# A change to a kernel

A Trainium2 kernel in raw Bass. Each change is traced through the code before it is run; then its result is given, and at the end why.

## The inputs

The reference program's inputs, by name, type and shape:

~~~text
L0_attn_dense: float32 [32, 256, 128]
L0_attn_adj_rows: int32 [16384]
L0_attn_adj_cols: int32 [16384]
L0_attn_adj_vals: float32 [16384]
L0_attn_wq: float32 [128, 32]
L0_attn_wk: float32 [128, 32]
L0_attn_wv_w: float32 [128, 128]
L0_attn_wv_b: float32 [128]
L0_attn_qkv_w: float32 [128, 1536]
L0_attn_out_w: float32 [512, 128]
L0_attn_out_b: float32 [128]
L0_attn_conv_w: float32 [8, 1, 33, 1]
L0_ffn_rhs: float32 [128, 128]
L1_attn_wq: float32 [128, 128]
L1_attn_bq: float32 [128]
L1_attn_wu: float32 [128, 128]
L1_attn_bu: float32 [128]
L1_ffn_router_w: float32 [128, 8]
L1_ffn_w0_kernel: float32 [8, 128, 688]
L1_ffn_w1_kernel: float32 [8, 128, 688]
L1_ffn_wo_kernel: float32 [8, 688, 128]
~~~

## The kernel

This version passes the check below. Parts that the changes do not touch are left out, as marked.

~~~python
from contextlib import ExitStack
import concourse.bass as bass
from concourse import mybir
F32 = mybir.dt.float32
BF16 = mybir.dt.bfloat16
I32 = mybir.dt.int32
ALU = mybir.AluOpType
ACT = mybir.ActivationFunctionType
AX = mybir.AxisListType
RMAX = bass.bass_isa.ReduceOp.max
RADD = bass.bass_isa.ReduceOp.add
P = 128
D = 128
NB, SEQ = 32, 256
TG = 8
NG = NB * SEQ // (TG * P)
# ... lines 17 to 19 left out
QMAX = 127.0
# ... lines 21 to 30 left out
E, CAP = 8, 256
HID = 688
HBLK = -(-HID // P)
# ... lines 34 to 36 left out
AH, AD = 16, 8
# ... lines 38 to 43 left out
PB = 8
NPC = TG * P // (PB * AB)
# ... lines 46 to 58 left out
class Chain:
    def __init__(self, eng, sem, base):
        self.eng, self.sem, self.base, self.k = eng, sem, base, 0
    def step(self, ins):
        ins.then_inc(self.sem, 1)
        self.k += 1
    def wait(self):
        self.eng.wait_ge(self.sem, self.base + self.k)
    def link(self, ins):
        self.step(ins)
        self.wait()
def build(nc, ins, out):
    ctx = ExitStack()
    with ctx:
        def sb(name, shape, dt=F32):
            return ctx.enter_context(nc.sbuf_tensor(name, shape, dt))
        S = Sems(lambda name: ctx.enter_context(nc.semaphore(name)))
# ... lines 76 to 79 left out
        PS = ctx.enter_context(nc.psum_tensor("PS", [P, 8, 512], F32))
        TR = PS[:, 0:2, :].rearrange("p a (t d) -> p (a t) d", d=P)
        H = PS[:, 2:6, :]
        Y = PS[:, 6:8, :]
        X = sb("X", [P, NG * TG, D])
# ... lines 85 to 88 left out
        xn = sb("xn", [P, TG, D])
        xnT = sb("xnT", [P, TG * P])
        tmp = sb("tmp", [P, TG, D])
        ident = sb("ident", [P, P])
# ... lines 93 to 101 left out
        wv = sb("wv", [P, D])
        wvb = sb("wvb", [P, D])
        qrhs = sb("qrhs", [P, D], BF16)
# ... lines 105 to 111 left out
        alpha = sb("alpha", [P, 2])
# ... lines 113 to 126 left out
        amax, qscale, qinv = [carve_small((TG,)) for _ in range(3)]
# ... lines 128 to 132 left out
        slot = carve_small((2, TG))
# ... lines 134 to 142 left out
            def take(self, shape, dt=F32):
                n = 1
                for v in shape:
                    n *= v
                words = n if dt != BF16 else (n + 1) // 2
                a = AR[:, self.at:self.at + words]
                self.at += words
                assert self.at <= ARENA, self.at
                if dt != F32:
                    a = a.bitcast(dt)
                if len(shape) == 2:
                    a = a.rearrange("p (a b) -> p a b", a=shape[0])
                if len(shape) == 3:
                    a = a.rearrange("p (a b c) -> p a b c", a=shape[0], b=shape[1])
                return a
        ar = Arena(0)
# ... lines 159 to 163 left out
        hid = [ar.take((HBLK, CAP)) for _ in range(2)]
        gl = [ar.take((512,)) for _ in range(2)]
        osb = ar.take((AH, CT // 4))
        mx = [ar.take((2, PB)) for _ in range(2)]
        mrest, mmid = ar.take((P,)), ar.take((P,), BF16)
        MP = [ar.take((P,), BF16) for _ in range(2)]
        qTf = tmp[:, :, :].rearrange("p a b -> p (a b)")
        r1 = xn[:, :, :].rearrange("p a b -> p (a b)")
        xe = [ar.take((2, D)) for _ in range(2)]
        xeT = [ar.take((CAP,)) for _ in range(2)]
# ... lines 174 to 179 stand in the diff
        oh = ar.take((2, TG, E))
        m_end = ar.at
        ar = Arena(0)
        wqkv = ar.take((3 * HEADS * DH,))
        wout = ar.take((4, D))
        qE = ar.take((WQK,))
        kE = ar.take((WQK,))
        wob = ar.take((D,))
# ... lines 188 to 204 left out
        xq = ar.take((TG, D))
        ar.at = b_keep
# ... lines 207 to 231 left out
        QD = dram("QD", (NQ, 3, P, QT), BF16)
# ... lines 233 to 261 left out
        L_B = 2 * NG
        L_MAIN = L_B + 1
        def ln_dve(dve, l, g):
            ch = Chain(dve, S["ln_ch"], l * LN_CH)
            def stats(h):
                for t in range(h * TG // 2, (h + 1) * TG // 2):
                    ch.step(dve.bn_stats(st[:, t, :], X[:, g * TG + t, :]))
                if h == 0:
                    return
                ch.wait()
                ch.step(dve.tensor_tensor(lsum, st[:, :, 1], st[:, :, 4], ALU.add))
                ch.step(dve.tensor_tensor(ldif, st[:, :, 1], st[:, :, 4], ALU.subtract))
                ch.step(dve.tensor_tensor(lvs, st[:, :, 2], st[:, :, 5], ALU.add))
                ch.wait()
                ch.link(dve.scalar_tensor_tensor(lq, ldif, D / 4.0, ldif, ALU.mult, ALU.mult))
                dve.tensor_tensor(lvar, lq, lvs, ALU.add).then_inc(S["ln_var"], 1)
            def scale():
                dve.wait_ge(S["ln_std"], l + 1)
                ch.link(dve.reciprocal(lrstd, lstd))
                dve.scalar_tensor_tensor(lnmr, lsum, -0.5, lrstd, ALU.mult, ALU.mult).then_inc(S["ln_sc"], 1)
                assert ch.k == LN_CH
            return lambda: stats(0), lambda: stats(1), scale
        def ln_act(act, l, g, to=xn):
            def root():
                act.wait_ge(S["ln_var"], l + 1)
                act.activation(lstd, lvar, ACT.Sqrt, bias=epsc[:, 0:1], scale=1.0 / D).then_inc(S["ln_std"], 1)
            def rows(lo):
                if lo == 0:
                    hold(act, S["ln_sc"], l + 1)
                for t in range(lo, lo + 2):
                    act.activation(to[:, t, :], X[:, g * TG + t, :], ACT.Identity, bias=lnmr[:, t:t + 1],
# ... lines 293 to 301 stand in the diff
                    pe.wait_ge(S["ln_xn"], TG * (l + 1))
                else:
                    pe.wait_ge(S["xnT"], 2 * u + 1)
                for t in range(HT):
                    mm = pe.transpose(SIDE[:, t * P:(t + 1) * P], xn[:, h * HT + t, :], ident[:, :])
                mm.then_inc(S["trx"], 1)
            return [lambda h=h: half(h) for h in range(2)]
        def turn_act(act, u):
            def half(h):
                act.wait_ge(S["trx"], 2 * u + h + 1)
                act.copy(xnT[:, h * HT * P:(h + 1) * HT * P], SIDE).then_inc(S["xnT"], 1)
            return [lambda h=h: half(h) for h in range(2)]
# ... lines 314 to 320 stand in the diff
                ch.link(dve.tensor_reduce(amax, rows[:, :, :], AX.X, ALU.max, apply_absolute_value=True))
                ch.link(dve.tensor_scalar(qscale, amax, 1e-12, 1.0 / QMAX, ALU.max, ALU.mult))
                ch.link(dve.reciprocal(qinv, qscale))
                for t in range(TG):
                    dve.tensor_scalar(tmp[:, t, :], rows[:, t, :], qinv[:, t:t + 1], MAGIC, ALU.mult,
# ... lines 326 to 337 stand in the diff
                    dve.nop().then_inc(S["q_half"], 1)
                else:
                    xg = X[:, bass.ds(g * TG, TG), :]
# ... lines 341 to 353 stand in the diff
            def product(h):
                if h == 0:
                    pe.wait_ge(S["q_qT"], n + 1)
                else:
# ... lines 358 to 364 stand in the diff
        NLT = P // LSEG
        def ln2(g):
            return 2 * NG - 1 if isinstance(g, int) and g == NG - 1 else 2 * g + 2
        def lm_dve(dve, g):
            dve.wait_ge(S["lm_mm"], g + 1)
            dve.tensor_copy(mT[:, bass.ds(g * TG * NLT, TG * NLT)], Y[:, 1, 0:TG * NLT]).then_inc(S["lm_cp"], 1)
        def lm_pe(pe, g):
            pe.wait_ge(S["ln_xn"], TG * (ln2(g) + 1))
            pe.wait_ge(S["lm_cp"], LEAD + g)
            for t in range(TG):
# ... lines 375 to 400 stand in the diff
                act.wait_ge(S["e_u"], 2 * n + h + 1)
                for v in range(2):
                    i = act.activation(by_parity(sg, h, v), by_parity(sg, h, v), ACT.Tanh, scale=nalpha[:, v:v + 1])
                i.then_inc(S["e_sg"], 1)
            def square():
# ... lines 406 to 435 stand in the diff
        def route_dve(dve, tab, g, f):
            ch = Chain(dve, S["r_ch"], f * MR_CH)
            def shift():
                dve.wait_ge(S["r_lg"], f + 1)
                lp = SIDE[:, 0:TG * E].rearrange("p (t e) -> p t e", t=TG)
                ch.link(dve.tensor_reduce(mxl, lp, AX.X, ALU.max))
                dve.tensor_tensor(lg, lp, bc3(mxl), ALU.subtract).then_inc(S["r_sh"], 1)
# ... lines 443 to 487 left out
        def route_act(act, f):
            act.wait_ge(S["r_sh"], f + 1)
            act.activation(raw, lg, ACT.Exp).then_inc(S["r_ex"], 1)
        def route_pe(pe, u, f):
            def logits():
                pe.wait_ge(S["xnT"], 2 * u + 2)
# ... lines 494 to 497 left out
            def counts():
# ... lines 499 to 501 left out
                pe.matmul(SIDE[:, 2 * P:3 * P], onesb[:, :], ob, start=True, stop=True).then_inc(S["r_cum"], 1)
# ... lines 503 to 511 left out
        def scatter_pool(pool, p, g, before):
            tab = table(p, g)
            hold(pool, S["m_idx%d" % tab], filled(p, g))
            if before is not None:
                for b in range(2):
                    hold(pool, S["m_ld%d" % b], 16 * E // 2 * (before + 1))
            for k in range(2):
                for t in range(TG):
                    pool.indirect_dma_start(
                        XE[p], bass.IndirectOffsetOnAxis(ap=sidx[tab][:, k, t:t + 1], axis=0), xn[:, t, :], None,
                        bounds_check=E * CAP - 1, oob_is_err=False).then_inc(S["m_scatter%d" % p], 16)
        def gather_pool(pool, p, g, n, v):
# ... lines 524 to 539 stand in the diff
                            dve.wait_ge(S["c_ch"], 8 * v + t + 1)
                        i = dve.scalar_tensor_tensor(X[:, g * TG + t, :], yg[:, k, t, :], gate[table(p, g)][:, k, t:t + 1],
# ... lines 542 to 544 left out
                if lo == TG - 2:
                    i.then_inc(S["m_cmb"], 1)
                    dve.wait_ge(S["m_cmb"], v + 1)
                    dve.nop().then_inc(S["x_done"], 1)
            return [lambda lo=lo: part(lo) for lo in range(0, TG, 2)]
# ... lines 550 to 571 left out
        def experts_act(act, n, beside):
            def turned(e):
                act.wait_ge(S["m_xt"], E * n + e + 1)
                act.copy(xeT[e % 2], PS[:, 0, 0:CAP]).then_inc(S["m_xeT"], 1)
            def across(e):
# ... lines 577 to 579 left out
                act.copy(yT, Y[:, 0, 0:CAP]).then_inc(S["m_yt"], 1)
            def store(p, e):
                act.wait_ge(S["m_yu"], E * n + e + 1)
                act.wait_ge(S["m_st"], LEAD + 16 * (E * n + e))
                act.copy(ysb.rearrange("p a b -> p (a b)"), PS[:, 0, CAP:2 * CAP]).then_inc(S["m_ysb"], 1)
# ... lines 585 to 614 left out
        def experts_pe(pe, n, beside):
# ... lines 616 to 624 left out
            def second(e):
# ... lines 626 to 628 left out
                for b in range(HBLK):
                    rows = slice(0, P) if b + 1 < HBLK else T1
# ... lines 631 to 687 left out
        A_CH = 2 + NPC * 4 + 4
# ... lines 689 to 697 left out
        def afront_dve(dve, n, ch):
            dve.wait_ge(S["a_hi"], 2 * n + 2)
            ch.link(dve.tensor_tensor(by_quad(r1), by_quad(qTf), QP[:, :, 0, :], ALU.subtract))
            ch.link(dve.tensor_copy(QP[:, :, 1, :], by_quad(r1)))
            dve.tensor_tensor(QP[:, :, 2, :], by_quad(r1), QP[:, :, 1, :], ALU.subtract).then_inc(S["a_qp"], 1)
        def afront_act(act, n):
            def half(h):
                act.wait_ge(S["a_q"], 2 * n + h + 1)
                sl = slice(h * 512, (h + 1) * 512)
                act.activation(qTf[:, sl], SIDE, ACT.Identity, bias=bqp[:, 0:1])
                act.activation(QP[:, h * NQ // 2:(h + 1) * NQ // 2, 0, :], by_quad(SIDE), ACT.Identity,
                               bias=bqp[:, 0:1]).then_inc(S["a_hi"], 1)
            return lambda: half(0), lambda: half(1)
        def afront_pe(pe, n, u):
            def half(h):
                if h == 0:
                    pe.wait_ge(S["xnT"], 2 * u + 2)
                else:
                    pe.wait_ge(S["a_hi"], 2 * n + 1)
                for k in range(2):
                    at = h * 512 + k * CT
                    mm = pe.matmul(SIDE[:, k * CT:(k + 1) * CT], wqT[:, :],
                                   xnT[:, at:at + CT].rearrange("p (j x) -> p x j", j=4),
                                   start=True, stop=True)
                mm.then_inc(S["a_q"], 1)
            return lambda: half(0), lambda: half(1)
        def load_kq(sp, n, c):
            rows = QD[2 * c:2 * c + 2].rearrange("q a (d g) t -> (a d) q (g t)", g=AH)
# ... lines 726 to 742 left out
        def attend_dve(dve, n, ch, beside):
# ... lines 744 to 756 left out
            def parts(c):
# ... lines 758 to 765 left out
                dve.tensor_tensor(MP[c % 2][64:64 + R, :], mrest[0:R, :], mmid[0:R, :],
                                  ALU.subtract).then_inc(S["a_mp"], 1)
            def out(c, r):
# ... lines 769 to 771 left out
                dve.tensor_copy(osb[:, :, r * AB:(r + 1) * AB],
                                Y[:, r % 2, 0:256].rearrange("p (g t) -> p g t", g=AH)).then_inc(S["a_osb"], 1)
# ... lines 774 to 803 left out
        def attend_pe(pe, n, beside, stored=None):
# ... lines 805 to 823 left out
            def maxima(c):
# ... lines 825 to 827 left out
                pe.transpose(side_bank(c)[0:2 * PB, :], mx[c % 2].rearrange("p a b -> p (a b)"),
                             ident[:, :]).then_inc(S["a_mxT"], 1)
# ... lines 830 to 897 left out
        def atail_sp(sp, n):
            sp.wait_ge(S["a_od"], 64 * NC * (n + 1))
            sp.dma_start(nf, OD[0:AD].rearrange("d g t -> (d g) t")).then_inc(S["a_num"], 16)
            for d in range(AD):
                sp.dma_start(xnT[d * AH:(d + 1) * AH, :], OD[AD]).then_inc(S["a_num"], 16)
        def atail_dve(dve, n, g, ch):
            def divide(q):
# ... lines 905 to 908 left out
                dve.tensor_tensor(nf[:, sl], nf[:, sl], xnT[:, sl], ALU.mult).then_inc(S["a_on"], 1)
            def bias():
                xg = X[:, bass.ds(g * TG, TG), :]
                dve.tensor_tensor(xg, xg, bu[:, :].rearrange("p (o d) -> p o d", o=1).broadcast_to([P, TG, D]),
                                  ALU.add).then_inc(S["a_bu"], 1)
            def add(h):
                dve.wait_ge(S["a_bu"], n + 1)
                dve.wait_ge(S["a_y"], 2 * n + h + 1)
                xg = X[:, bass.ds(g * TG + h * HT, HT), :]
                dve.tensor_tensor(xg, xg, side_tiles(), ALU.add).then_inc(S["a_add"], 1)
                if h == 1:
                    dve.wait_ge(S["a_add"], 2 * n + 2)
                    dve.nop().then_inc(S["x_done"], 1)
            return [lambda q=q: divide(q) for q in range(4)] + [lambda: add(0), lambda: add(1), bias]
        def atail_pe(pe, n):
            def half(h):
                pe.wait_ge(S["a_on"], 4 * n + 2 * h + 2)
                if h == 1:
                    pe.wait_ge(S["a_add"], 2 * n + 1)
                for t in range(HT):
                    u = h * HT + t
                    mm = pe.matmul(SIDE[:, t * P:(t + 1) * P], nf[:, u * P:(u + 1) * P], wuT[:, :],
                                   start=True, stop=True)
                mm.then_inc(S["a_y"], 1)
            return lambda: half(0), lambda: half(1)
        def hold(eng, sem, v):
            eng.wait_ge(sem, v)
            eng.sem_inc(S["held"], 1)
# ... lines 937 to 983 left out
        def b_pe(pe):
            pe.wait_ge(S["ln_xn"], TG * (L_B + 1))
# ... lines 986 to 1002 left out
            pe.wait_ge(*B("qT", 1))
# ... lines 1004 to 1124 left out
        def b_act(act):
# ... lines 1126 to 1129 left out
            act.copy(dT0, PS[:, 0, 0:SEQ]).then_inc(B("dT")[0], 1)
            act.wait_ge(*B("qk", 1))
            act.mul(qT0.rearrange("p a b -> p (a b)"), H[:, 0:2, :].rearrange("p a b -> p (a b)"),
                    DH ** -0.5).then_inc(B("qT")[0], 1)
# ... lines 1134 to 1156 left out
            act.copy(XBT.rearrange("p a b -> p (a b)"), PS[:, 0, 0:2 * P]).then_inc(B("XBT")[0], 1)
            act.wait_ge(*B("a3t", 1))
            act.copy(at3T.rearrange("p a b -> p (a b)"), H[:, 0, :]).then_inc(B("a3T")[0], 1)
# ... lines 1160 to 1162 left out
            act.copy(at1T.rearrange("p a b -> p (a b)"), H[:, 0, :]).then_inc(B("a1T")[0], 1)
# ... lines 1164 to 1166 left out
            with act.Fori(0, PINV) as it:
                act.wait_ge(S["pv_p"], it + 1)
                act.copy(PTs.rearrange("p a b -> p (a b)"), H[:, 1, 0:2 * P]).then_inc(S["pv_pt"], 1)
# ... lines 1170 to 1172 left out
            act.copy(xg0[:, :, :].rearrange("p a b -> p (a b)"), Y[:, 0, 0:2 * P]).then_inc(S["xg0"], 1)
            act.wait_ge(*B("qe", 1))
            act.copy(qe0[0:WQK, :], H[0:WQK, 0, 0:SEQ]).then_inc(B("qe0")[0], 1)
            act.wait_ge(*B("nam", 1))
            act.activation(eal, araw, ACT.Exp, bias=nam, accum_out=esm).then_inc(B("eal")[0], 1)
            act.wait_ge(S["alpha"], 1)
# ... lines 1179 to 1222 left out
        def b_dve(dve):
# ... lines 1224 to 1233 left out
            dve.tensor_copy(v0, Y).then_inc(B("v0")[0], 1)
# ... lines 1235 to 1251 left out
            dve.tensor_tensor(s3, s3, bc(mx2, 64, LM), ALU.subtract).then_inc(B("sh")[0], 1)
# ... lines 1253 to 1305 left out
            with dve.Fori(0, PINV) as it:
                for a, (diag, ready, done) in enumerate(((7.0, "pv_p", "pv_u1"), (15.0, "pv_w", "pv_u2"),
                                                         (13.0, "pv_y", "pv_u3"))):
                    dve.wait_ge(S[ready], it + 1)
                    dve.scalar_tensor_tensor(U, ident2, diag, H[:, (0, 2, 3)[a], 0:2 * P].rearrange(
                        "p (a b) -> p a b", a=2), ALU.mult, ALU.subtract).then_inc(S[done], 1)
# ... lines 1312 to 1324 left out
            dve.tensor_tensor(enc0, xg0[:, :, :], xn[:, 0:2, :], ALU.add).then_inc(B("enc")[0], 1)
# ... lines 1326 to 1330 left out
            for u in range(2):
                dve.tensor_tensor_reduce(out=cacc[:, u, :], in0=Y[:, 1, u * SEQ:(u + 1) * SEQ], in1=Wadj[:, u, :],
# ... lines 1333 to 1335 left out
            ch.link(dve.tensor_reduce(am1, amx, AX.X, ALU.max))
            dve.tensor_scalar(nam, am1, -1.0, None, ALU.mult).then_inc(B("nam")[0], 1)
            dve.wait_ge(*B("ets", 1))
# ... lines 1339 to 1351 stand in the diff
            def has(self, d):
                return self.r is not None or 0 <= self.i + d < NG
            def g(self, d):
                return self.i + d if self.r is None else self.r + (self.i + d)
            def run(self, seq, kind, back=0):
                n = 0
                for j in range(FIRST, self.i - back + 1):
                    for name, d in seq:
                        if j == self.i - back and name == kind:
                            return n if self.r is None else self.r * len(seq) + n
                        n += 0 <= j + d < NG
            def heavy(self, kind, d):
                return self.run(EXPERTS, kind) if self.has(d) else None
        class Beside:
# ... lines 1366 to 1370 left out
            def put(self, *pairs):
                for slot, f in pairs:
                    self.at.setdefault(slot, []).append(f)
        FIRST_SCORES = [4 + 2 * b for b in range(PB + 2)]
        def hasten(R, heavy, light):
            if R.i != 0:
                return light
            for slot in sorted(light.at):
                heavy.put(*((slot * HP // NS, f) for f in light.at[slot]))
            return Beside()
# ... lines 1381 to 1389 stand in the diff
                return "m0" if R.r is not None or R.i < NG else "attention" if R.i == NG else "round before"
        NEXT = Round(NG + 1)
        def late(slot):
            return 7 + slot * 2 // 3
        def round_dve(dve):
            def r1(R):
                g = R.g(-2)
                ln = ln_dve(dve, L_MAIN + R.run(NORMS, "r1"), g)
                rt = route_dve(dve, table(1, g), g, R.run(ROUTES, "r1"))
                return [(0, lambda: hold(dve, S["x_done"], NG + R.run(UPDATES, "a", 1) + 1)),
                        (0, ln[0]), (1, ln[1]), (3, ln[2]), *zip((11, 14, 15, 16, 18, 19, 20, 21), rt)]
            def one(R):
# ... lines 1402 to 1404 left out
                if r1_beside(R) == "m0":
                    b.put(*r1(R))
                if R.has(-3):
                    cc = combine_dve(dve, 1, R.g(-3), R.run(SUMS, "c1"))
                    b.put((7, cc[0]), (8, cc[1]), (9, cc[2]), (10, cc[3]))
                n = R.g(-1) if R.has(-1) else None
# ... lines 1411 to 1436 stand in the diff
                attend_dve(dve, n, ch, b)
# ... lines 1438 to 1450 stand in the diff
                if n is not None:
                    assert ch.k == A_CH - 2
            rounds(dve, one)
        def round_act(act):
            def r1(R):
                g = R.g(-2)
                ln = ln_act(act, L_MAIN + R.run(NORMS, "r1"), g)
                tr = turn_act(act, R.run(TURNS, "r1"))
                return [(2, ln[0]), *zip((4, 4, 5, 5), ln[1:]), (7, tr[0]), (9, tr[1]),
                        (12, lambda: route_act(act, R.run(ROUTES, "r1")))]
            def one(R):
                if R.i == 0:
                    act.wait_ge(S["a_ones"], ONES)
# ... lines 1464 to 1488 stand in the diff
                experts_act(act, R.heavy("m0", 0), m0)
                n = R.g(-1) if R.has(-1) else None
                attend_act(act, n, b)
                b = Beside(1)
                if R.has(0):
                    g = R.g(0)
# ... lines 1495 to 1504 stand in the diff
                experts_act(act, R.heavy("m1", -2), b)
            rounds(act, one)
        def round_pe(pe):
            def r1(R):
                u = R.run(TURNS, "r1")
                tr = turn_pe(pe, L_MAIN + R.run(NORMS, "r1"), u)
                rt = route_pe(pe, u, R.run(ROUTES, "r1"))
                return [(6, tr[0]), (8, tr[1]), (10, rt[0]), (17, rt[1])]
            def one(R):
                b = Beside()
                if r1_beside(R) == "m0":
# ... lines 1516 to 1532 stand in the diff
                experts_pe(pe, R.heavy("m0", 0), m0)
                attend_pe(pe, n, b, E * R.run(EXPERTS, "m1"))
# ... lines 1535 to 1546 stand in the diff
                    b.put(*((late(slot), f) for slot, f in r1(NEXT)))
                experts_pe(pe, R.heavy("m1", -2), b)
# ... lines 1549 to 1554 stand in the diff
                    f = tile[k].rearrange("p g t -> p (g t)").bitcast(F32)
                    ch.link(pool.memset(f[32:64, :], 0.0))
# ... lines 1557 to 1559 left out
                ch.link(pool.memset(VA[k][:, :, :, AD:AD + 1], 1.0))
                ch.link(pool.memset(MP[k], 0.0))
# ... lines 1562 to 1581 stand in the diff
        def round_sp(sp):
            def one(R):
                b = Beside()
                if R.has(-3):
                    g = R.g(-3)
                    def store(g=g):
                        sp.wait_ge(S["x_done"], NG + R.run(UPDATES, "c1") + 1)
# ... lines 1589 to 1609 left out
        def _(sp):
# ... lines 1611 to 1627 left out
        def _(pool):
# ... lines 1629 to 1674 left out
            ch.step(pool.memset(xnT[:, 0:D], 0.0))
# ... lines 1676 to 1678 left out
            for p in range(2):
                pool.dma_start(XE[p].rearrange("(s p) d -> p s d", p=P),
                               xnT[:, 0:D].rearrange("p (s d) -> p s d", s=1).broadcast_to(
                                   [P, E * CAP // P, D])).then_inc(S["xe0"], 16)
            pool.wait_ge(S["flat"], 16 * nload)
# ... lines 1684 to 1690 stand in the diff
        def _(act):
            for o, i in flat:
                act.dma_start(o, i, allow_slow_non_contiguous=True).then_inc(S["flat"], 16)
            act.dma_start(tmp[:, 0, :], ins["L0_ffn_rhs"]).then_inc(S["rhs"], 16)
# ... lines 1695 to 1701 left out
            act.copy(wuT[:, :], TR[:, 1, :]).then_inc(S["w_cp"], 1)
# ... lines 1703 to 1730 left out
        def _(dve):
# ... lines 1732 to 1746 left out
            dve.tensor_copy(qrhs[:, :], Y[:, 0, 0:64].bitcast(BF16)).then_inc(S["r_cp"], 1)
            dve.tensor_copy(RS[:, :], Y[:, 1, 0:P]).then_inc(S["r_cp"], 1)
# ... lines 1749 to 1752 left out
            for part in ln_dve(dve, 0, 0):
                part()
            def first_dve(g):
# ... lines 1756 to 1762 stand in the diff
                    l1[0]()
                    l1[1]()
# ... lines 1765 to 1770 left out
                qq[1]()
# ... lines 1772 to 1789 left out
        def _(pe):
# ... lines 1791 to 1793 left out
            pe.transpose(TR[:, 0, :], tmp[:, 1, :], ident[:, :]).then_inc(S["w_tr"], 1)
            pe.wait_ge(S["w_pm"], 1)
            pe.transpose(TR[:, 1, :], tmp[:, 7, :], ident[:, :]).then_inc(S["w_tr"], 1)
            pe.transpose(TR[:, 2, :], tmp[:, 0, :], ident[:, :]).then_inc(S["w_tr"], 1)
            pe.wait_ge(S["r_q"], 1)
            pe.transpose(Y[:, 0, 0:64].bitcast(BF16), tmp[:, 4, 0:64].bitcast(BF16), identb[:, :])
            pe.matmul(Y[:, 1, 0:P], tmp[:, 6, :], tmp[:, 5, :], start=True, stop=True).then_inc(S["r_tr"], 1)
# ... lines 1801 to 1807 stand in the diff
                edges_pe(pe, g, 1, 3)
                qq[0]()
                qq[1]()
                edges_pe(pe, g, 3, 5)
                qq[2]()
                edges_pe(pe, g, 5, 16)
            first_pe(0)
            with pe.Fori(0, NG - 2) as i:
# ... lines 1816 to 1837 left out
~~~

## The check

Each version is built for the chip and then run in the instruction-level simulator with its race detector on. The run must end, and the outputs must be finite and agree with the reference within bounds. A version can fail by a data race, a semaphore race, a deadlock, NaN or inf, wrong values, a read of memory that it has not written, or a refusal by the build. The simulator fills memory that was never written with NaN and refuses most reads of bytes that still belong to an earlier tile.

## Change 1, to the kernel above

~~~diff
--- before.py
+++ after.py
@@ -174,6 +174,8 @@
         ysb = ar.take((2, D))
         yT = ar.take((CAP,))
         yg = ar.take((2, TG, D))
+        xn2 = ar.take((TG, D))
+        tmp2, xnT2 = yg[:, 0], yg[:, 1].rearrange("p t d -> p (t d)")
         ohb = ar.take((2, TG * E), BF16)
         raw, lg, t64a, t64b, pos2 = (ar.take((TG, E)), ar.take((TG, E)), ar.take((TG, E)), ar.take((TG, E)),
                                      ar.take((2, TG, E)))
@@ -293,9 +295,10 @@
                                    scale=lrstd[:, t:t + 1]).then_inc(S["ln_xn"], 1)
             return [root] + [lambda lo=lo: rows(lo) for lo in range(0, TG, 2)]
         SIDE = PS[:, 1, :]
+        SIDE2 = Y[:, 1, :]
         HT = TG // 2
-        def side_tiles():
-            return SIDE.rearrange("p (t d) -> p t d", d=D)
+        def side_tiles(side=SIDE):
+            return side.rearrange("p (t d) -> p t d", d=D)
         def turn_pe(pe, l, u):
             def half(h):
                 if h == 0:
@@ -314,7 +317,12 @@
         Q_CH = 3 + 8
         qT = xnT[:, 0:TG * P // 2].bitcast(BF16)
         qI = xnT[:, TG * P // 2:].bitcast(BF16).rearrange("p (t d) -> p t d", t=TG)
-        def q_dve(dve, n, g, l, rows=xn):
+        qT2 = xnT2[:, 0:TG * P // 2].bitcast(BF16)
+        qI2 = xnT2[:, TG * P // 2:].bitcast(BF16).rearrange("p (t d) -> p t d", t=TG)
+        FIRST_Q = (tmp, SIDE, qT, qI)
+        ROUND_Q = (tmp2, SIDE2, qT2, qI2)
+        def q_dve(dve, n, g, l, rows, where):
+            tmp, side, qT, _ = where
             ch = Chain(dve, S["q_ch"], n * Q_CH)
             def quant():
                 dve.wait_ge(S["ln_xn"], TG * (l + 1))
@@ -326,12 +334,12 @@
                                       ALU.add).then_inc(S["q_t"], 1)
             def turned():
                 dve.wait_ge(S["q_tr"], n + 1)
-                dve.tensor_scalar(qT, SIDE.bitcast(BF16), -QMAX, None, ALU.max).then_inc(S["q_qT"], 1)
+                dve.tensor_scalar(qT, side.bitcast(BF16), -QMAX, None, ALU.max).then_inc(S["q_qT"], 1)
             def scaled(h):
                 dve.wait_ge(S["q_mm"], 2 * n + h + 1)
                 for t in range(HT):
                     u = h * HT + t
-                    ch.step(dve.scalar_tensor_tensor(tmp[:, u, :], side_tiles()[:, t, :], qscale[:, u:u + 1],
+                    ch.step(dve.scalar_tensor_tensor(tmp[:, u, :], side_tiles(side)[:, t, :], qscale[:, u:u + 1],
                                                      RS[:, :], ALU.mult, ALU.mult))
                 ch.wait()
                 if h == 0:
@@ -341,13 +349,15 @@
                     dve.tensor_tensor(xg, xg, tmp[:, :, :], ALU.add).then_inc(S["x_done"], 1)
                     assert ch.k == Q_CH
             return quant, turned, lambda: scaled(0), lambda: scaled(1)
-        def q_pool(pool, n):
+        def q_pool(pool, n, where):
+            tmp, _, _, qI = where
             hold(pool, S["q_t"], TG * (n + 1))
             pool.tensor_scalar(qI, tmp[:, :, :], MAGIC, QMAX, ALU.subtract, ALU.min).then_inc(S["q_int"], 1)
-        def q_pe(pe, n):
+        def q_pe(pe, n, where):
+            _, side, qT, qI = where
             def turn():
                 pe.wait_ge(S["q_int"], n + 1)
-                yb = SIDE.bitcast(BF16)
+                yb = side.bitcast(BF16)
                 for t in range(TG):
                     mm = pe.transpose(yb[:, t * P:(t + 1) * P], qI[:, t, :], identb[:, :])
                 mm.then_inc(S["q_tr"], 1)
@@ -358,7 +368,7 @@
                     pe.wait_ge(S["q_half"], n + 1)
                 for t in range(HT):
                     u = h * HT + t
-                    mm = pe.matmul(SIDE[:, t * P:(t + 1) * P], qT[:, u * P:(u + 1) * P], qrhs[:, :],
+                    mm = pe.matmul(side[:, t * P:(t + 1) * P], qT[:, u * P:(u + 1) * P], qrhs[:, :],
                                    start=True, stop=True)
                 mm.then_inc(S["q_mm"], 1)
             return turn, lambda: product(0), lambda: product(1)
@@ -375,26 +385,26 @@
                 mm = pe.matmul(Y[:, 1, t * NLT:(t + 1) * NLT], xn[:, t, :], avg, start=True, stop=True)
             mm.then_inc(S["lm_mm"], 1)
         E_CH = 8
-        sg = xnT[:, :].rearrange("p (t d) -> p t d", t=TG)
+        sg = xnT2.rearrange("p (t d) -> p t d", t=TG)
         def by_parity(tiles, h, v):
             return tiles.rearrange("p (b u) d -> p b u d", u=2)[:, h * HT // 2:(h + 1) * HT // 2, v, :]
         def e_dve(dve, n, g):
             def gated(h):
                 dve.wait_ge(S["e_mm"], 2 * n + h + 1)
-                dve.tensor_tensor(sg[:, h * HT:(h + 1) * HT, :], side_tiles(),
+                dve.tensor_tensor(sg[:, h * HT:(h + 1) * HT, :], side_tiles(SIDE2),
                                   wvb[:, :].rearrange("p (o d) -> p o d", o=1).broadcast_to([P, HT, D]),
                                   ALU.add).then_inc(S["e_vb"], 1)
                 if h == 0:
                     dve.wait_ge(S["e_enc"], n + 1)
                 dve.wait_ge(S["e_vb"], 2 * n + h + 1)
                 for v in range(2):
-                    i = dve.scalar_tensor_tensor(by_parity(tmp[:, :, :], h, v), by_parity(sg, h, v), alpha[:, v:v + 1],
-                                                 by_parity(xn[:, :, :], h, v), ALU.mult, ALU.subtract)
+                    i = dve.scalar_tensor_tensor(by_parity(tmp2, h, v), by_parity(sg, h, v), alpha[:, v:v + 1],
+                                                 by_parity(xn2, h, v), ALU.mult, ALU.subtract)
                 i.then_inc(S["e_u"], 1)
             def add():
                 dve.wait_ge(S["e_fin"], n + 1)
                 xg = X[:, bass.ds(g * TG, TG), :]
-                dve.scalar_tensor_tensor(xg, tmp[:, :, :], 2.0, xg, ALU.mult, ALU.add).then_inc(S["x_done"], 1)
+                dve.scalar_tensor_tensor(xg, tmp2, 2.0, xg, ALU.mult, ALU.add).then_inc(S["x_done"], 1)
             return lambda: gated(0), lambda: gated(1), add
         def e_act(act, n):
             def sigmoid(h):
@@ -406,30 +416,45 @@
                 act.wait_ge(S["e_sg"], 2 * n + 2)
                 act.activation(sg, sg, ACT.Square, bias=half_c[:, 0:1], scale=0.5).then_inc(S["e_sw"], 1)
             return lambda: sigmoid(0), lambda: sigmoid(1), square
-        def e_pe(pe, n, u):
+        def e_turn_pe(pe, l, n):
+            def half(h):
+                if h == 0:
+                    pe.wait_ge(S["ln_xn"], TG * (l + 1))
+                else:
+                    pe.wait_ge(S["e_xT"], 2 * n + 1)
+                for t in range(HT):
+                    mm = pe.transpose(SIDE2[:, t * P:(t + 1) * P], xn2[:, h * HT + t, :], ident[:, :])
+                mm.then_inc(S["e_tr"], 1)
+            return [lambda h=h: half(h) for h in range(2)]
+        def e_turn_act(act, n):
+            def half(h):
+                act.wait_ge(S["e_tr"], 2 * n + h + 1)
+                act.copy(xnT2[:, h * HT * P:(h + 1) * HT * P], SIDE2).then_inc(S["e_xT"], 1)
+            return [lambda h=h: half(h) for h in range(2)]
+        def e_pe(pe, n):
             def values(h):
                 if h == 0:
-                    pe.wait_ge(S["xnT"], 2 * u + 2)
+                    pe.wait_ge(S["e_xT"], 2 * n + 2)
                 else:
                     pe.wait_ge(S["e_vb"], 2 * n + 1)
                 for t in range(HT):
                     v = h * HT + t
-                    mm = pe.matmul(SIDE[:, t * P:(t + 1) * P], xnT[:, v * P:(v + 1) * P], wv[:, :],
+                    mm = pe.matmul(SIDE2[:, t * P:(t + 1) * P], xnT2[:, v * P:(v + 1) * P], wv[:, :],
                                    start=True, stop=True)
                 mm.then_inc(S["e_mm"], 1)
             return lambda: values(0), lambda: values(1)
-        def e_pool(pool, n, u):
-            pool.wait_ge(S["trx"], 2 * u + 2)
-            x4 = xn[:, :, :].rearrange("p (b u) d -> p b u d", u=2)
+        def e_pool(pool, n):
+            pool.wait_ge(S["e_tr"], 2 * n + 2)
+            x4 = xn2.rearrange("p (b u) d -> p b u d", u=2)
             for v in range(2):
                 i = pool.tensor_tensor(x4[:, :, v, :], x4[:, :, v, :],
                                        xg0[:, v:v + 1, :].broadcast_to([P, TG // 2, D]), ALU.add)
                 i.then_inc(S["e_enc"] if v else S["e_enc0"], 1)
             pool.wait_ge(S["e_u"], 2 * n + 2)
             pool.wait_ge(S["e_sw"], n + 1)
-            pool.tensor_tensor(tmp[:, :, :], tmp[:, :, :], sg, ALU.mult).then_inc(S["e_p1"], 1)
+            pool.tensor_tensor(tmp2, tmp2, sg, ALU.mult).then_inc(S["e_p1"], 1)
             pool.wait_ge(S["e_p1"], n + 1)
-            pool.tensor_tensor(tmp[:, :, :], tmp[:, :, :], xn[:, :, :], ALU.add).then_inc(S["e_fin"], 1)
+            pool.tensor_tensor(tmp2, tmp2, xn2, ALU.add).then_inc(S["e_fin"], 1)
         def bc3(v):
             return v.rearrange("p (t o) -> p t o", o=1).broadcast_to([P, TG, E])
         MR_CH = 1 + 3 + 5 + 2 + 5 + 1 + TG + 2 + 3 + 2 + 3 + 1 + 1
@@ -524,16 +549,15 @@
             hold(pool, S["m_st"], LEAD + 16 * E * (n + 1))
             if not (isinstance(v, int) and v == 0):
                 hold(pool, S["m_cmb"], v)
-            for k in range(2):
-                for t in range(TG):
+            for t in range(TG):
+                for k in range(2):
                     pool.indirect_dma_start(
                         yg[:, k, t, :], None, YE[p],
                         bass.IndirectOffsetOnAxis(ap=gidx[table(p, g)][:, k, t:t + 1], axis=0),
-                        bounds_check=E * CAP - 1, oob_is_err=False).then_inc(S["m_gather"], 16)
+                        bounds_check=E * CAP - 1, oob_is_err=False).then_inc(S["m_gather%d" % (t // 2)], 16)
         def combine_dve(dve, p, g, v):
             def part(lo):
-                if lo == 0:
-                    dve.wait_ge(S["m_gather"], 256 * (v + 1))
+                dve.wait_ge(S["m_gather%d" % (lo // 2)], 64 * (v + 1))
                 for k in range(2):
                     for t in range(lo, lo + 2):
                         if k == 1:
@@ -1339,13 +1363,13 @@
             ch.link(dve.reciprocal(ers, ets))
             ch.link(dve.tensor_scalar(alpha[:, :], eal, ers, None, ALU.mult))
             dve.tensor_scalar(nalpha[:, :], alpha[:, :], -0.5, None, ALU.mult).then_inc(S["alpha"], 1)
-        NORMS = (("r1", -2), ("e", 1), ("q", 1), ("r0", 1), ("a", 0))
-        TURNS = (("r1", -2), ("e", 1), ("r0", 1), ("a", 0))
+        NORMS = (("r1", -2), ("r0", 1), ("e", 2), ("a", 0), ("q", 2))
+        TURNS = (("r1", -2), ("r0", 1), ("a", 0))
         ROUTES = (("r1", -2), ("r0", 1))
         EXPERTS = (("m0", 0), ("m1", -2))
         SUMS = (("c1", -3), ("c0", 0))
-        UPDATES = (("c1", -3), ("e", 1), ("q", 1), ("c0", 0), ("a", -1))
-        FIRST, LOOP, LAST = -1, 3, NG + 2
+        UPDATES = (("c1", -3), ("c0", 0), ("a", -1), ("e", 2), ("q", 2))
+        FIRST, LOOP, LAST = -2, 3, NG + 2
         class Round:
             def __init__(self, i, r=None):
                 self.i, self.r = i, r
@@ -1381,9 +1405,9 @@
         def rounds(eng, one):
             for i in range(FIRST, LOOP):
                 one(Round(i))
-            with eng.Fori(0, NG - 1 - LOOP) as r:
+            with eng.Fori(0, NG - 2 - LOOP) as r:
                 one(Round(LOOP, r))
-            for i in range(NG - 1, LAST + 1):
+            for i in range(NG - 2, LAST + 1):
                 one(Round(i))
         def r1_beside(R):
             if R.has(-2):
@@ -1411,26 +1435,17 @@
                 ch = None if n is None else Chain(dve, S["a_ch"], n * A_CH + 2)
                 if n is not None:
                     b.put(*zip(FIRST_SCORES, attend_dve(dve, n, ch, None)))
-                if R.has(1):
-                    b.put(*zip((0, 0, 0) if R.i == 0 else (20, 21, 23),
-                               ln_dve(dve, L_MAIN + R.run(NORMS, "e"), R.g(1))))
                 m0, b = b, Beside()
                 if R.has(1):
                     g = R.g(1)
-                    lq_ = ln_dve(dve, L_MAIN + R.run(NORMS, "q"), g)
                     lr = ln_dve(dve, L_MAIN + R.run(NORMS, "r0"), g)
-                    ee = e_dve(dve, g, g)
-                    qq = q_dve(dve, NG + g, g, L_MAIN + R.run(NORMS, "q"))
                     rt = route_dve(dve, table(0, g), g, R.run(ROUTES, "r0"))
-                    b.put((11, ee[0]), (13, ee[1]), (19, ee[2]),
-                          (20, lambda: hold(dve, S["x_done"], NG + R.run(UPDATES, "e") + 1)),
-                          (20, lq_[0]), (21, lq_[1]), (23, lq_[2]), (28, qq[0]), (34, qq[1]), (36, qq[2]), (38, qq[3]),
-                          (39, lambda: hold(dve, S["x_done"], NG + R.run(UPDATES, "q") + 1)),
-                          (39, lr[0]), (40, lr[1]), (42, lr[2]), *zip((51, 53, 54, 55, 57, 58, 59, 60), rt))
+                    b.put((8, lambda: hold(dve, S["x_done"], NG + R.run(UPDATES, "q", 1) + 1)),
+                          (8, lr[0]), (9, lr[1]), (11, lr[2]), *zip((26, 28, 36, 38, 41, 42, 44, 45), rt))
                 b = hasten(R, m0, b)
                 if R.has(0):
                     cc = combine_dve(dve, 0, R.g(0), R.run(SUMS, "c0"))
-                    b.put((43, cc[0]), (44, cc[1]), (45, cc[2]), (46, cc[3]))
+                    b.put((32, cc[0]), (33, cc[1]), (34, cc[2]), (35, cc[3]))
                 if r1_beside(R) == "attention":
                     b.put(*r1(R))
                 experts_dve(dve, R.heavy("m0", 0), m0)
@@ -1438,13 +1453,22 @@
                 b = Beside()
                 if R.has(-1):
                     ta = atail_dve(dve, n, n, ch)
-                    b.put((2, ta[6]), (3, ta[0]), (3, ta[1]), (4, ta[2]), (4, ta[3]), (5, ta[4]), (7, ta[5]))
+                    b.put((2, ta[6]), (4, ta[0]), (4, ta[1]), (5, ta[2]), (5, ta[3]), (7, ta[4]), (9, ta[5]))
+                if R.has(2):
+                    ge = R.g(2)
+                    le = ln_dve(dve, L_MAIN + R.run(NORMS, "e"), ge)
+                    lq_ = ln_dve(dve, L_MAIN + R.run(NORMS, "q"), ge)
+                    ee = e_dve(dve, ge, ge)
+                    qq = q_dve(dve, NG + ge, ge, L_MAIN + R.run(NORMS, "q"), xn2, ROUND_Q)
+                    b.put((0, le[0]), (1, le[1]), (2, le[2]), (9, ee[0]), (10, ee[1]), (14, ee[2]),
+                          (14, lambda: hold(dve, S["x_done"], NG + R.run(UPDATES, "e") + 1)),
+                          (14, lq_[0]), (15, lq_[1]), (16, lq_[2]), (19, qq[0]), (21, qq[1]), (22, qq[2]), (23, qq[3]))
                 if R.has(0):
                     g = R.g(0)
                     la = ln_dve(dve, L_MAIN + R.run(NORMS, "a"), g)
-                    b.put((5, lambda: hold(dve, S["x_done"], NG + R.run(UPDATES, "c0") + 1)),
-                          (5, la[0]), (6, la[1]), (7, la[2]),
-                          (18, lambda: afront_dve(dve, g, Chain(dve, S["a_ch"], g * A_CH))))
+                    b.put((3, lambda: hold(dve, S["x_done"], NG + R.run(UPDATES, "c0") + 1)),
+                          (3, la[0]), (4, la[1]), (6, la[2]),
+                          (19, lambda: afront_dve(dve, g, Chain(dve, S["a_ch"], g * A_CH))))
                 if R.i == NG:
                     b.put(*((late(slot), f) for slot, f in r1(NEXT)))
                 experts_dve(dve, R.heavy("m1", -2), b)
@@ -1464,25 +1488,18 @@
                 b = Beside(0)
                 if r1_beside(R) == "m0":
                     b.put(*r1(R))
-                le = ln_act(act, L_MAIN + R.run(NORMS, "e"), R.g(1)) if R.has(1) else None
-                if R.has(1):
-                    b.put((0 if R.i == 0 else 22, le[0]))
                 m0, b = b, Beside()
                 if R.has(1):
                     g = R.g(1)
-                    lq_ = ln_act(act, L_MAIN + R.run(NORMS, "q"), g)
                     lr = ln_act(act, L_MAIN + R.run(NORMS, "r0"), g)
-                    te = turn_act(act, R.run(TURNS, "e"))
                     t0 = turn_act(act, R.run(TURNS, "r0"))
-                    ee = e_act(act, g)
+                    b.put((10, lr[0]))
                     if R.has(-2):
-                        b.put((3, lambda: hold(act, S["m_scatter1"], 256 * (R.g(-2) + 1))))
+                        b.put((16, lambda: hold(act, S["m_scatter1"], 256 * (R.g(-2) + 1))))
                     elif R.i == 0:
-                        b.put((3, lambda: hold(act, S["m_scatter0"], 256)))
-                    b.put(*zip((3, 4, 5, 6), le[1:]), (7, te[0]), (9, te[1]), (13, ee[0]), (15, ee[1]), (15, ee[2]),
-                          (22, lq_[0]), (24, lambda: act.wait_ge(S["e_fin"], g + 1)), *zip((24, 25, 26, 27), lq_[1:]),
-                          (41, lr[0]), *zip((43, 44, 45, 46), lr[1:]), (47, t0[0]), (49, t0[1]),
-                          (52, lambda: route_act(act, R.run(ROUTES, "r0"))))
+                        b.put((16, lambda: hold(act, S["m_scatter0"], 256)))
+                    b.put(*zip((16, 17, 18, 19), lr[1:]), (21, t0[0]), (23, t0[1]),
+                          (27, lambda: route_act(act, R.run(ROUTES, "r0"))))
                 b = hasten(R, m0, b)
                 if r1_beside(R) == "attention":
                     b.put(*r1(R))
@@ -1495,10 +1512,21 @@
                     la = ln_act(act, L_MAIN + R.run(NORMS, "a"), g)
                     ta = turn_act(act, R.run(TURNS, "a"))
                     fa = afront_act(act, g)
-                    b.put((6, la[0]))
+                    b.put((5, la[0]))
                     if R.has(1):
-                        b.put((8, lambda: hold(act, S["m_scatter0"], 256 * (R.g(1) + 1))))
-                    b.put(*zip((8, 8, 9, 9), la[1:]), (11, ta[0]), (13, ta[1]), (15, fa[0]), (17, fa[1]))
+                        b.put((7, lambda: hold(act, S["m_scatter0"], 256 * (R.g(1) + 1))))
+                    b.put(*zip((7, 7, 8, 8), la[1:]), (12, ta[0]), (14, ta[1]), (16, fa[0]), (18, fa[1]))
+                if R.has(2):
+                    ge = R.g(2)
+                    le = ln_act(act, L_MAIN + R.run(NORMS, "e"), ge, xn2)
+                    lq_ = ln_act(act, L_MAIN + R.run(NORMS, "q"), ge, xn2)
+                    te = e_turn_act(act, ge)
+                    ee = e_act(act, ge)
+                    if R.has(0):
+                        b.put((6, lambda: hold(act, S["m_cmb"], R.run(SUMS, "c0") + 1)))
+                    b.put((1, le[0]), *zip((3, 3, 4, 4), le[1:]), (6, te[0]), (7, te[1]),
+                          (11, ee[0]), (12, ee[1]), (12, ee[2]), (15, lq_[0]),
+                          (17, lambda: act.wait_ge(S["e_fin"], ge + 1)), *zip((17, 17, 18, 18), lq_[1:]))
                 if R.i == NG:
                     b.put((late(4), lambda: hold(act, S["m_scatter1"], 256 * (NG - 1))))
                     b.put(*((late(slot), f) for slot, f in r1(NEXT)))
@@ -1516,17 +1544,15 @@
                     b.put(*r1(R))
                 n = R.g(-1) if R.has(-1) else None
                 if n is not None:
+                    if R.has(1):
+                        b.put((FIRST_SCORES[0], lambda: pe.wait_ge(S["x_done"], NG + R.run(UPDATES, "q", 1) + 1)))
                     b.put(*zip(FIRST_SCORES, attend_pe(pe, n, None)))
                 m0, b = b, Beside()
                 if R.has(1):
                     g = R.g(1)
-                    te = turn_pe(pe, L_MAIN + R.run(NORMS, "e"), R.run(TURNS, "e"))
                     t0 = turn_pe(pe, L_MAIN + R.run(NORMS, "r0"), R.run(TURNS, "r0"))
-                    ee = e_pe(pe, g, R.run(TURNS, "e"))
-                    qq = q_pe(pe, NG + g)
                     rt = route_pe(pe, R.run(TURNS, "r0"), R.run(ROUTES, "r0"))
-                    b.put((6, te[0]), (8, te[1]), (10, ee[0]), (12, ee[1]), (33, qq[0]), (35, qq[1]), (37, qq[2]),
-                          (46, t0[0]), (48, t0[1]), (50, rt[0]), (56, rt[1]))
+                    b.put((20, t0[0]), (22, t0[1]), (24, rt[0]), (40, rt[1]))
                 b = hasten(R, m0, b)
                 if r1_beside(R) == "attention":
                     b.put(*r1(R))
@@ -1535,12 +1561,20 @@
                 b = Beside()
                 if R.has(-1):
                     ta = atail_pe(pe, n)
-                    b.put((4, ta[0]), (6, ta[1]))
+                    b.put((6, ta[0]), (8, ta[1]))
+                if R.has(2):
+                    ge = R.g(2)
+                    te = e_turn_pe(pe, L_MAIN + R.run(NORMS, "e"), ge)
+                    ee = e_pe(pe, ge)
+                    qq = q_pe(pe, NG + ge, ROUND_Q)
+                    b.put((5, te[0]), (6, te[1]), (8, ee[0]), (9, ee[1]), (20, qq[0]), (21, qq[1]), (22, qq[2]))
                 if R.has(0):
                     g, u = R.g(0), R.run(TURNS, "a")
                     tr = turn_pe(pe, L_MAIN + R.run(NORMS, "a"), u)
                     fa = afront_pe(pe, g, u)
-                    b.put((10, tr[0]), (12, tr[1]), (14, fa[0]), (16, fa[1]))
+                    if R.has(-1):
+                        b.put((11, lambda: pe.wait_ge(S["a_add"], 2 * n + 2)))
+                    b.put((11, tr[0]), (13, tr[1]), (15, fa[0]), (17, fa[1]))
                 if n is not None and R.has(-2):
                     pe.wait_ge(S["a_osb"], 4 * NC * (n + 1))
                 if R.i == NG:
@@ -1549,6 +1583,7 @@
             rounds(pe, one)
         ONES = 4 * DEPTH + 2 * 3
         def ones_pool(pool):
+            pool.wait_ge(S["q_int"], NG + 1)
             ch = Chain(pool, S["a_ones"], 0)
             for k in range(DEPTH):
                 for tile in (KA, QA):
@@ -1562,20 +1597,27 @@
             assert ch.k == ONES
         def round_pool(pool):
             def one(R):
+                def settled():
+                    if R.has(1):
+                        hold(pool, S["x_done"], NG + R.run(UPDATES, "q", 1) + 1)
                 if R.has(-2) and R.i == NG + 1:
                     scatter_pool(pool, 1, R.g(-2), R.run(EXPERTS, "m1", 1))
                 if R.has(-3):
+                    settled()
                     gather_pool(pool, 1, R.g(-3), R.run(EXPERTS, "m1", 1), R.run(SUMS, "c1"))
                 if R.has(-2) and R.i != NG + 1:
                     scatter_pool(pool, 1, R.g(-2), R.run(EXPERTS, "m1", 1) if R.has(-3) else None)
                 if R.has(0) and R.i != 0:
+                    settled()
                     gather_pool(pool, 0, R.g(0), R.run(EXPERTS, "m0"), R.run(SUMS, "c0"))
                 if R.has(1):
-                    e_pool(pool, R.g(1), R.run(TURNS, "e"))
-                    q_pool(pool, NG + R.g(1))
-                    if R.i == 0:
-                        gather_pool(pool, 0, 0, 0, 0)
                     scatter_pool(pool, 0, R.g(1), R.run(EXPERTS, "m0") if R.has(0) else None)
+                if R.i == 0:
+                    settled()
+                    gather_pool(pool, 0, 0, 0, 0)
+                if R.has(2):
+                    e_pool(pool, R.g(2))
+                    q_pool(pool, NG + R.g(2), ROUND_Q)
                 if R.i == FIRST:
                     ones_pool(pool)
             rounds(pool, one)
@@ -1684,7 +1726,7 @@
             pool.tensor_copy(tmp[:, 7, :].rearrange("p (d g) -> p d g", g=AH),
                              tmp[:, 2, :].rearrange("p (g d) -> p d g", g=AH)).then_inc(S["w_pm"], 1)
             with pool.Fori(0, NG) as g:
-                q_pool(pool, g)
+                q_pool(pool, g, FIRST_Q)
             b_pool(pool)
             round_pool(pool)
         @block.scalar
@@ -1756,7 +1798,7 @@
                 last = isinstance(g, int) and g == NG - 1
                 l1 = None if last else ln_dve(dve, 2 * g + 1, g + 1)
                 l2 = ln_dve(dve, ln2(g), g)
-                qq = q_dve(dve, g, g, 2 * g, xq)
+                qq = q_dve(dve, g, g, 2 * g, xq, FIRST_Q)
                 qq[0]()
                 if not last:
                     hold(dve, S["x_load"], LEAD + 16 * (g + 2))
@@ -1801,7 +1843,7 @@
             pe.wait_ge(S["r_cp"], 2)
             edges_open_pe(pe)
             def first_pe(g):
-                qq = q_pe(pe, g)
+                qq = q_pe(pe, g, FIRST_Q)
                 edges_pe(pe, g, 0, 1)
                 if not isinstance(g, int) or g > 0:
                     lm_pe(pe, g - 1)
~~~

### Trace

1. The diff, hunk by hunk.
   - Arena: `xn2` takes TG*D = 1024 words (4 KiB). `tmp2` and `xnT2` are the two halves of `yg`.
   - `SIDE2 = Y[:, 1, :]` is PSUM bank 7; `side_tiles` takes a side.
   - `q_*` take a tuple (tmp, side, qT, qI); the first phase passes `FIRST_Q`, the rounds `ROUND_Q`.
   - `e_*` move to `xn2`, `xnT2`, `tmp2`, `SIDE2`, with new turns on `e_tr` and `e_xT`.
   - `m_gather` splits into `m_gather0..3`.
   - NORMS and UPDATES are reordered and TURNS loses e; e and q run at distance 2; FIRST = -2; the loop ends one round earlier.
   - The slots of DVE, ACT and PE move: e and q now sit beside m1.
   - Pool: `settled()`, a new order, and a `q_int` wait in `ones_pool`.

2. Space and operands. `xn2` adds 4096 bytes per partition to the arena overlay, guarded by `assert self.at <= ARENA`. The value of ARENA is left out, so no total can be formed. The views are 4-byte, with bitcasts on even halves, and `qI2` and `qT2` occupy separate 512-word halves of `xnT2`. Pool touches `tmp2`, `xn2` and `xnT2`, all SBUF. The Trainium skill's PSUM page bars Pool from PSUM, and no Pool operand lies there.

3. Round counts. NG = 32*256/1024 = 8. Static rounds are -2..2, the loop covers 3..5 (`Fori(0, 3)`), then 6..10. In rounds 3..5 all five UPDATES and NORMS are valid: c1 needs i >= 3, and e and q need i+2 <= 7. So `self.r * len(seq)` advances by the true count. With `back=1`, the distance from q in round 2 to q in round 3 is c1, c0, a, e, q = 5, which agrees.

4. Do the counters match DVE order? `x_done`: c1 (m0 slots 7..10), c0 (32..35), a (`ta[5]`, slot 9), e (slot 14), q (slot 23). That is the UPDATES order. Norms on DVE: r1, r0, e (0, 1, 2), a (3, 4, 6), q (14, 15, 16). ACT rows: e at 3..4, a at 7..8, q at 17..18. This is NORMS order, so `ln_xn`, `ln_var`, `ln_std` and `ln_sc` thresholds hold.

5. Shared `lrstd`/`lnmr`: can `la[2]` overwrite them while e rows read? `la[2]` waits `ln_std`, raised by the root at ACT slot 5, after the e rows at slots 3 and 4. The skill's tensor-engine page gives ACT a strict FIFO, and the kernel itself counts on a last increment covering earlier work (`i.then_inc(S["e_sg"], 1)`). The overwrite is excluded.

6. Does e in `yg` collide with gathers? In round R the c0 gather fills `yg`; combine c0 reads it, then `m_cmb` rises. ACT holds `m_cmb` at `run(SUMS, "c0") + 1` before the first copy into `xnT2`; DVE writes `tmp2` later in its own order. For rounds -2 and -1 no gather exists. Conversely the c1 gather comes after `settled()`, which waits for q of round R-1 in `x_done`; by then the `tmp2` reads and, through `q_mm`, the PE reads of `qT2` are over. At i = 7, has(1) is false, but round 5 ran the last q (group 7) and round 6 settled it.

7. Gather counts: each `m_gather(t // 2)` receives 2 values of t times 2 of k times 16 = 64 per gather, and each part waits `64 * (v + 1)`. The next gather is held by `m_cmb` v, so another gather's increments cannot fill a wait. At v = 0 there is no earlier gather.

8. Bank 7: attention `out` copies `Y[:, r % 2, 0:256]`. PE waits `a_osb` before m1 only with has(-2), so does round 1 lack it? There `te[0]` waits `ln_xn`, from ACT rows after `ln_sc`, from DVE work issued after the osb copies. DVE is FIFO, so those reads precede the write. Before the next attention, PE waits q's `x_done` at `FIRST_SCORES[0]`. In the printed m1 expert lines, bank 6 (`Y[:, 0, 0:CAP]`) and bank 0 are read, not bank 7.

9. Bank 1 and `xnT`: the a norm no longer trails the attention update. The turn for a could overwrite SIDE under `add(1)`, and ACT's copy overwrites `xnT`, which the divides use. The added `pe.wait_ge(S["a_add"], 2 * n + 2)` at slot 11 stands in front of `tr[0]`, and ACT's copy waits `trx`, so both are ordered. In round 0, has(-1) is false and the earlier reader is routing on DVE, ahead of `la`.

10. `xn`: a's rows hold `m_scatter0` at 256*(g(1)+1), and r0's rows hold `m_scatter1`, or `m_scatter0` 256 in round 0. In round 1 the scatter of group 1 was held by a's rows in round 0. The removed turn of e leaves no unguarded reader, since e now uses `xn2`.

11. Inside e and q: Pool changes `xn2` after `e_tr` 2n+2. q's rows wait `e_fin`, the last Pool read of `xn2` and `sg`. `quant` writes `tmp2` after the e add on the same engine. `qI2` is written after `e_p1` on Pool. The next e turn writes SIDE2 after a DVE norm that follows `scaled(1)`. No access in the chain is left unordered.

12. Deadlock? PE `te[1]` (6) needs ACT slot 6, `ee[1]` (9) needs DVE slot 9, and `qq[1]` (21) and `qq[2]` (22) need DVE slots 21 and 22. These same-slot edges are tighter than the old spacing; the slot bodies of the experts are mostly left out, so a cycle with them is neither shown nor excluded. The e and q edges alone run forward. Pool reaches `e_pool` after scatter and gather, whose inputs come from the previous round, the attention stage and m0, so `e_enc` is not blocked by this round's m1. In round 0 the scatter of group 1 goes before the gather and needs loads and routing from m0 only.

13. Routing tables: combine c0 (32..35) now falls between route parts at 28 and 36. Before, it preceded all of them. Which part writes `gate` or `gidx` is left out, as is `table`. In round 0 the old order already ran the group 1 route ahead of combining group 0, with its own table choice.

14. Start: the first e writes `xn2` in the arena right after the b phase. ACT's rows follow DVE's whole b phase through `ln_sc`. `ones_pool` now waits `q_int` NG+1, met by Pool's own preceding `q_pool`.

15. Forecast: no printed line shows a fault. The riskiest new access is `xnT2` over `yg`, closed by the `m_cmb` hold and `settled()`. The remaining risks are the unseen arena size, the table writes and the same-slot edges. A pass is expected.

Verdict before the run: it passes the check (chance of passing: 67 in 100).

### Result

The version deadlocked.

~~~text
DeadlockException: Deadlock detected!
simulate(): machine quiescent with 22 timeline(s) still parked — deadlock:
  Core 0: DVE waits for an instruction of its own.
  The program has branches, so an instruction said to be still to come may never run.
  Core 0: DVE is stuck at I-14729 (EventSemaphore, just before kernel.py:270): x_done (Sem126) is 45 and must be >= 46. DVE I-14755 (EventSemaphore, just before kernel.py:282) would add 1, but comes 19 instructions after this wait, on the same engine; 2 more instructions would add to it.
  Core 0: PE is stuck at I-24835 (Matmult, kernel.py:683): m_hid (Sem185) is 343 and must be >= 344. DVE I-14747 (TensorTensor, kernel.py:592) would add 1, but comes 14 instructions after I-14729, where DVE is stuck; 40 more instructions would add to it.
  Core 0: ACT is stuck at I-7434 (Activation, kernel.py:289): ln_var (Sem158) is 56 and must be >= 57. DVE I-14745 (TensorTensor, kernel.py:279) would add 1, but comes 13 instructions after I-14729, where DVE is stuck.
  Core 0: SP is stuck at I-1070 (DMACopy,
~~~

## Trying a fix

DVE waits for `x_done` 46 and has 45. The update of round 8, item a, is number 2+2+3+4+4+5+5+5+3+3+2 = 38, so it makes 8 + 38 = 46. At `R.i == NG` the call `r1(NEXT)` holds for exactly this count, at slot `late(0)` = 7. The change moved `ta[5]`, whose nop raises that count, from slot 7 to slot 9 and left `late` alone. DVE therefore waits for its own later nop, 19 instructions on. PE (`m_hid` 344) and ACT (`ln_var` 57) wait for DVE; the SP line is cut. The hold must follow `ta[5]`. Adding 2 in `late` follows the tail's shift on DVE, ACT and PE together, and keeps the tail's new slots. The other printed `x_done` holds name earlier rounds or work placed before them.

~~~diff
--- before.py
+++ after.py
@@ -1415,5 +1415,5 @@
         NEXT = Round(NG + 1)
         def late(slot):
-            return 7 + slot * 2 // 3
+            return 9 + slot * 2 // 3
         def round_dve(dve):
             def r1(R):
~~~

`late(0)` becomes 9, and `ta[5]` is put first in that slot, so its nop precedes the hold. All engines shift the norm, turn and route of `NEXT` by 2, so their mutual spacing stays. The last slot is 23, which q already uses beside m1. No count or space changes. What remains is the left-out expert code at the new slots, and a fault in rounds 9 and 10, which the deadlock may have hidden. A pass is likely. Chance of passing: 86 in 100.

The patched version passed the check.

The run confirms that the patched version passes; it was not run on a chip. The patch cures the fault: `ta[5]` and the hold share slot 9, with `ta[5]` put first. It places the `NEXT` norm, turn and route beside m1 in round 8 two slots later than both the first kernel and change 1 had them, and keeps every moved slot of the change. The shift of the ACT and PE entries was not tested alone. Moving only the DVE slots of `r1(NEXT)` would also put the hold behind `ta[5]`, but it would change their spacing to the ACT and PE slots, and it was not run.

## Why change 1 failed

The rule is that an engine which waits for its own increment must issue that increment first. In this code the work of a slot runs on the DVE in the order in which `put` appended it, and lower slots run before higher ones. The lines that run the slots are left out; the deadlock message and the patch that passed agree with this order.

Before the change `ta[5]` and the hold both stood in slot 7, and `ta` was put first. That alone protected the pair. The Trainium skill's tensor-engine page says that VectorE's queue is strict FIFO, so a chip would likely hang too (not run).

The trace in hindsight. Step 12 went wrong. It examined only "`te[1]` (6) needs ACT slot 6" and similar edges across engines, then left a cycle "neither shown nor excluded". It never evaluated round `R.i == NG`, where `b.put(*((late(slot), f) for slot, f in r1(NEXT)))` shares the table with `ta`. Step 4 placed `ta[5]` at slot 9 and compared the order of increments, but not the order of waits on the same engine. Evaluating `late(0)` against slot 9 would have shown the failure. All these lines are printed, so step 15's "no printed line shows a fault" was false.

Step 3 listed rounds 6..10 but did not place their slots.

To carry over. When slots of work are moved, evaluate every wait put into the same slot table in the special first and last rounds too, including those placed through a helper such as `late`. For each wait on a semaphore that the same engine raises, check that the increment is issued earlier.
